# Adapter-activation transpose moved from TensorE to 32x32 VectorE transposes, with the residual and transposed-h buffers placed over dead input buffers

A Trainium2 kernel in raw Bass, reviewed for correctness before it was run.

## The reference

~~~python
import numpy as np
import jax
import jax.numpy as jnp
def _softmax(x, axis=-1):
    return jax.nn.softmax(x, axis=axis)
def _gelu(x):
    return jax.nn.gelu(x, approximate=True)
def _silu(x):
    return jax.nn.silu(x)
def _sigmoid(x):
    return jax.nn.sigmoid(x)
def _layernorm(x, axis=-1, eps=1e-05):
    m = jnp.mean(x, axis=axis, keepdims=True)
    v = jnp.var(x, axis=axis, keepdims=True)
    return (x - m) / jnp.sqrt(v + eps)
def _scatter_add(tgt, idx, src, axis=0):
    return tgt.at[idx].add(src)
def _segment_sum(src, seg, n):
    return jax.ops.segment_sum(src, seg, n)
kernel_name = 'mk_adaln_ffn_d1_seqx_r8_59cd53'
def setup_inputs(seed: int=0):
    np.random.seed(seed)
    _w = jnp.asarray
    def _rec_inputs():
        import jax
        import jax.numpy as jnp
        _rk = jax.random.key(seed)
        x = -0.000125 + 0.9999 * jax.random.normal(jax.random.fold_in(_rk, 1), (8, 128, 512), jnp.float32)
        _lenS = 128 - jax.random.randint(jax.random.fold_in(_rk, 7), (8,), 0, max(1, 128 // 4) + 1, jnp.int32)
        _lenS2 = 128 - jax.random.randint(jax.random.fold_in(_rk, 8), (8,), 0, max(1, 128 // 4) + 1, jnp.int32)
        itok_B_0_23 = jax.random.randint(jax.random.fold_in(_rk, 11), (8,), 0, 24, jnp.int32)
        return (x, itok_B_0_23)
    x, itok_B_0_23 = _rec_inputs()
    def _L0_cond_setup():
        import jax, jax.numpy as jnp
        import numpy as np
        R = 16
        ALPHA = 32
        SCALING = ALPHA / R
        SLOTS = 32
        IN_F = 512
        OUT_F = 512
        B, T = (8, 128)
        key = jax.random.key(seed)
        k1, k2, k3, k4, k5, k6 = jax.random.split(key, 6)
        x = jax.random.normal(k1, (B, T, IN_F), dtype=jnp.float32)
        adapter_mapping = jax.random.randint(k2, (B,), 0, SLOTS, dtype=jnp.int32)
        W = jax.random.normal(k3, (OUT_F, IN_F), dtype=jnp.float32) * 0.02
        b = jax.random.normal(k4, (OUT_F,), dtype=jnp.float32) * 0.02
        lora_As = jax.random.normal(k5, (SLOTS, IN_F, R), dtype=jnp.float32) * 0.02
        lora_Bs = jax.random.normal(k6, (SLOTS, R, OUT_F), dtype=jnp.float32) * 0.02
        return {'x': x, 'adapter_mapping': adapter_mapping, 'W': W, 'b': b, 'lora_As': lora_As, 'lora_Bs': lora_Bs}
    _L0_cond_all = _L0_cond_setup()
    _L0_cond_in = {k: v for k, v in _L0_cond_all.items() if k in ('W', 'b', 'lora_As', 'lora_Bs')}
    del _L0_cond_all
    def _L0_ffn_setup():
        import jax, jax.numpy as jnp
        import numpy as np
        NUM_EXPERTS = 8
        TOP_K = 2
        RANK = 16
        LORA_ALPHA = 32
        SCALING = LORA_ALPHA / RANK
        key = jax.random.key(seed)
        ks = jax.random.split(key, 6)
        B, S, D_IN, D_OUT = (4, 256, 512, 512)
        x = jax.random.normal(ks[0], (B, S, D_IN), dtype=jnp.float32)
        W_base = jax.random.normal(ks[1], (D_OUT, D_IN), dtype=jnp.float32) * 0.02
        b_base = jax.random.normal(ks[2], (D_OUT,), dtype=jnp.float32) * 0.02
        W_router = jax.random.normal(ks[3], (NUM_EXPERTS, D_IN), dtype=jnp.float32) * 0.02
        A = jax.random.normal(ks[4], (NUM_EXPERTS, RANK, D_IN), dtype=jnp.float32) * 0.02
        Bm = jax.random.normal(ks[5], (D_OUT, RANK), dtype=jnp.float32) * 0.02
        Bm = jnp.broadcast_to(Bm, (NUM_EXPERTS, D_OUT, RANK)) * jnp.arange(1, NUM_EXPERTS + 1, dtype=jnp.float32)[:, None, None] * 0.2
        return {'x': x, 'W_base': W_base, 'b_base': b_base, 'W_router': W_router, 'A': A, 'B': Bm}
    _L0_ffn_all = _L0_ffn_setup()
    _L0_ffn_in = {k: v for k, v in _L0_ffn_all.items() if k in ('W_base', 'b_base', 'W_router', 'A', 'B')}
    del _L0_ffn_all
    return {'x': x, 'itok_B_0_23': itok_B_0_23, 'L0_cond_W': _L0_cond_in['W'], 'L0_cond_b': _L0_cond_in['b'], 'L0_cond_lora_As': _L0_cond_in['lora_As'], 'L0_cond_lora_Bs': _L0_cond_in['lora_Bs'], 'L0_ffn_W_base': _L0_ffn_in['W_base'], 'L0_ffn_b_base': _L0_ffn_in['b_base'], 'L0_ffn_W_router': _L0_ffn_in['W_router'], 'L0_ffn_A': _L0_ffn_in['A'], 'L0_ffn_B': _L0_ffn_in['B']}
def reference(x, itok_B_0_23, L0_cond_W, L0_cond_b, L0_cond_lora_As, L0_cond_lora_Bs, L0_ffn_W_base, L0_ffn_b_base, L0_ffn_W_router, L0_ffn_A, L0_ffn_B):
    import jax
    import jax.numpy as jnp
    def _L0_cond_ref(x, adapter_mapping, W, b, lora_As, lora_Bs):
        import jax, jax.numpy as jnp
        import numpy as np
        R = 16
        ALPHA = 32
        SCALING = ALPHA / R
        SLOTS = 32
        IN_F = 512
        OUT_F = 512
        B, T = (8, 128)
        base_out = jnp.einsum('bti,oi->bto', x, W) + b
        A = lora_As[adapter_mapping]
        Bm = lora_Bs[adapter_mapping]
        lora_h = jnp.einsum('bti,bir->btr', x, A)
        lora_out = jnp.einsum('btr,bro->bto', lora_h, Bm)
        return base_out + lora_out * SCALING
    def _L0_ffn_ref(x, W_base, b_base, W_router, A, B):
        import jax, jax.numpy as jnp
        import numpy as np
        NUM_EXPERTS = 8
        TOP_K = 2
        RANK = 16
        LORA_ALPHA = 32
        SCALING = LORA_ALPHA / RANK
        bs, seq, d_in = x.shape
        T = bs * seq
        xf = x.reshape(T, d_in)
        base = xf @ W_base.T + b_base
        logits = xf @ W_router.T
        rw, sel = jax.lax.top_k(logits, TOP_K)
        rw = jax.nn.softmax(rw, axis=-1)
        onehot = jax.nn.one_hot(sel, NUM_EXPERTS, dtype=rw.dtype)
        w = jnp.einsum('tk,tke->te', rw, onehot)
        h = jnp.einsum('td,erd->ter', xf, A)
        lora = jnp.einsum('ter,te,eor->to', h, w, B) * SCALING
        return (base + lora).reshape(bs, seq, -1)
    x = x + _L0_ffn_ref(_L0_cond_ref(x, itok_B_0_23, L0_cond_W, L0_cond_b, L0_cond_lora_As, L0_cond_lora_Bs), L0_ffn_W_base, L0_ffn_b_base, L0_ffn_W_router, L0_ffn_A, L0_ffn_B)
    return x
_drawn_inputs = setup_inputs
def setup_inputs(seed=0):
    import zlib
    import numpy as np
    out = dict(_drawn_inputs(seed))
    spreads = {}
    factors = {'L0_cond_b': 5.398, 'L0_ffn_b_base': 2.906, 'L0_ffn_W_router': 2.826, 'L0_ffn_A': 7.18}
    for name, (base, spread) in spreads.items():
        noise = np.random.default_rng([zlib.crc32(name.encode()), seed]).standard_normal(out[name].shape)
        drawn = base * np.exp(spread * noise) if base else spread * noise
        out[name] = jnp.asarray(drawn.astype(out[name].dtype))
    for name, factor in factors.items():
        out[name] = (out[name] * factor).astype(out[name].dtype)
    return out
~~~

## The kernel before

This version passed the check below.

~~~python
from contextlib import ExitStack
import concourse.bass as bass
from concourse import mybir
F32 = mybir.dt.float32
F32R = mybir.dt.float32r
BF16 = mybir.dt.bfloat16
I32 = mybir.dt.int32
U32 = mybir.dt.uint32
ALU = mybir.AluOpType
ACT = mybir.ActivationFunctionType
P = 128
D = 512
KB = D // P
NB = 8
R = 16
NE = 8
SLOTS = 32
IDLE = 28
SCALING = 2.0
WC = D + NE + NE * R
PAIRS = NB // 2
PT = 2 * P
AHEAD = 4
CH = D + WC
CB = CH + 4
NT = NE + NE * R
QB = 280
QA = D - QB
WA = NT + QA
COLS = [slice(0, QB), slice(QB, WC)]
W0_PIECES = [slice(D - P, D + QB), slice(D + QB, CB), slice(0, D - P)]
HSTEP = P + R
LROW, HROW, CROW = 2 * R, 4 * R, 6 * R
GK = CROW + 2
AW = R + WA + R
T0 = 512 - P
PARTS = [(b, s) for b in range(NB - 2) for s in range(2)] + [(NB - 2, 1), (NB - 1, 1), (NB - 2, 0), (NB - 1, 0)]
def nth(b, s):
    return PARTS.index((b, s)) + 1
def build(nc, x, xn_in, w, tbl, idx, bbase, bt, out):
    with ExitStack() as ctx:
        def sb(name, shape, dt=F32):
            return ctx.enter_context(nc.sbuf_tensor(name, shape, dt))
        def sem(name):
            return ctx.enter_context(nc.semaphore(name))
        wt = sb("wt", [P, KB, CB])
        xt = sb("xt", [P, PAIRS, KB, PT])
        xn = sb("xn", [P, NB, D])
        ab = sb("ab", [P, NB, 2, KB, R])
        btt = sb("btt", [P, D])
        idx_sb = sb("idx_sb", [1, NB], I32)
        wt_hi = sb("wt_hi", [P, KB, CH], F32R)
        wt_lo = sb("wt_lo", [P, KB, CH], F32R)
        x_hi = sb("x_hi", [P, PAIRS, KB, PT], F32R)
        x_lo = sb("x_lo", [P, PAIRS, KB, PT], F32R)
        as_hl = sb("as_hl", [P, NB, KB, 2, R], F32R)
        bs_hi = sb("bs_hi", [P, KB, NB, R], F32R)
        bs_lo = sb("bs_lo", [P, KB, NB, R], F32R)
        bt_hi = sb("bt_hi", [P, D], F32R)
        bt_lo = sb("bt_lo", [P, D], F32R)
        am = sb("am", [P, KB, 2, AW], F32R)
        bm = sb("bm", [P, KB, 2, QB], F32R)
        g_hl = sb("g_hl", [P, 2, WC], F32R)
        g_st = sb("g_st", [P, PAIRS, WC], F32R)
        bsum = sb("bsum", [P, WC])
        bsum_hl = sb("bsum_hl", [P, 2, WC], F32R)
        h_stack = sb("h_stack", [P, PAIRS, 2 * HSTEP])
        h_t = sb("h_t", [P, PAIRS, 2, P], F32R)
        top = sb("top", [P, PAIRS, 2, 8])
        top_at = sb("top_at", [P, PAIRS, 2, 8], U32)
        onehot = sb("onehot", [P, PAIRS, 2, 2, NE])
        diff = sb("diff", [P, PAIRS, 2, 2])
        wk = sb("wk", [P, PAIRS, 2, 2])
        whot = sb("whot", [P, PAIRS, 2, 2, NE])
        we = sb("we", [P, PAIRS, 2, NE])
        hw = sb("hw", [P, PAIRS, 2, P])
        hw_hi = sb("hw_hi", [P, NB, P], F32R)
        hw_lo = sb("hw_lo", [P, NB, P], F32R)
        ident = sb("ident", [P, P])
        ones = sb("ones", [P, P])
        ones_r = sb("ones_r", [P, P], F32R)
        iota = sb("iota", [P, NE])
        ps = ctx.enter_context(nc.psum_tensor("ps", [P, 8, 512], F32))
        G_BANK, C_BANK = 0, 2
        def first_bank(p):
            return 0 if p % 2 else 4
        def a_bank(b):
            return ps[:, first_bank(b // 2) + b % 2, :]
        def b_bank(b):
            return ps[:, first_bank(b // 2) + 2 + b % 2, :]
        def rt_at(b):
            return 0 if b % 2 else R
        def a_scratch(p):
            n = first_bank(p)
            return ps[:, n:n + 2, T0:]
        def b_scratch(p):
            n = first_bank(p) + 2
            return ps[:, n:n + 2, T0:]
        def across(p, even, odd, width):
            at = first_bank(p) * 512 + even
            step = 512 + odd - even
            flat = ps[:].rearrange("p b c -> p (b c)")
            return flat[:, at:at + 2 * step].rearrange("p (t c) -> p t c", t=2)[:, :, 0:width]
        w0_in = [sem(f"w0_in{n}") for n in range(len(W0_PIECES))]
        w_in = [sem(f"w_in{k}") for k in range(KB)]
        idx_in = sem("idx_in")
        ab_in = sem("ab_in")
        x_in = [sem(f"x_in{p}") for p in range(PAIRS)]
        xn_in_done = [sem(f"xn_in{p}") for p in range(PAIRS)]
        bt_in = sem("bt_in")
        bbase_in = sem("bbase_in")
        bsum_zero = sem("bsum_zero")
        const = sem("const")
        id_zero = sem("id_zero")
        ones_rounded = sem("ones_rounded")
        w0_hi_done = sem("w0_hi_done")
        w_hi_done = sem("w_hi_done")
        wc_hi_done = sem("wc_hi_done")
        w_lo_done = sem("w_lo_done")
        wc_lo_done = sem("wc_lo_done")
        ab_hi_done = sem("ab_hi_done")
        bs_lo_done = sem("bs_lo_done")
        as_lo_done = sem("as_lo_done")
        bt_hi_done = sem("bt_hi_done")
        bt_lo_done = sem("bt_lo_done")
        x_hi_done = sem("x_hi_done")
        x_lo_done = sem("x_lo_done")
        m_done = sem("m_done")
        m_hi_done = sem("m_hi_done")
        m_lo_done = sem("m_lo_done")
        bsum_done = sem("bsum_done")
        bsum_hi_done = sem("bsum_hi_done")
        bsum_lo_done = sem("bsum_lo_done")
        g_done = sem("g_done")
        g_hi_done = sem("g_hi_done")
        g_lo_done = sem("g_lo_done")
        c_done = sem("c_done")
        c_hi_done = sem("c_hi_done")
        c_lo_done = sem("c_lo_done")
        gst_in = [sem(f"gst_in{p}") for p in range(PAIRS)]
        cst_in = sem("cst_in")
        as_put = sem("as_put")
        a_done = sem("a_done")
        stack_done = sem("stack_done")
        ht_ps = sem("ht_ps")
        ht_done = sem("ht_done")
        ht_lo_done = sem("ht_lo_done")
        slot_done = sem("slot_done")
        diff_done = sem("diff_done")
        share_done = sem("share_done")
        hw_done = sem("hw_done")
        hwt_ps = sem("hwt_ps")
        hw_hi_done = sem("hw_hi_done")
        hw_lo_done = sem("hw_lo_done")
        dve_step = sem("dve_step")
        f_done = sem("f_done")
        out_ready = sem("out_ready")
        out_written = sem("out_written")
        block = ctx.enter_context(nc.Block())
        @block.sync
        def _(sp):
            for n in (0, 2):
                sp.dma_start(wt[:, 0, W0_PIECES[n]], w[:, 0, W0_PIECES[n]]).then_inc(w0_in[n], 16)
            for k in range(1, KB - 1):
                sp.dma_start(wt[:, k, :], w[:, k, :]).then_inc(w_in[k], 16)
            sp.dma_start(wt[:, KB - 1, :], w[:, KB - 1, :]).then_inc(w_in[KB - 1], 16)
            sp.dma_start(xt[:, 0], x[:, 0]).then_inc(x_in[0], 16)
            sp.wait_ge(idx_in, 16)
            for b in range(NB):
                slot = sp.value_load(idx_sb[0:1, b:b + 1], min_val=0, max_val=SLOTS - 1)
                sp.dma_start(ab[:, b].rearrange("p c k r -> p (c k r)"),
                             tbl[bass.ds(slot, 1)].rearrange("s p n -> (s p) n")).then_inc(ab_in, 16)
            sp.dma_start(xt[:, 1], x[:, 1]).then_inc(x_in[1], 16)
            sp.dma_start(btt[:], bt).then_inc(bt_in, 16)
            for p in range(2, PAIRS):
                sp.dma_start(xt[:, p], x[:, p]).then_inc(x_in[p], 16)
            for p in range(PAIRS):
                rows = slice(2 * R * p, 2 * R * (p + 1))
                if p == 0:
                    sp.wait_ge(g_hi_done, 2)
                sp.dma_start(g_st[0:LROW, p, :].bitcast(F32),
                             g_hl[rows, 0, :].bitcast(F32)).then_inc(gst_in[p], 16)
                sp.dma_start(g_st[HROW:CROW, p, :].bitcast(F32),
                             g_hl[rows, 0, :].bitcast(F32)).then_inc(gst_in[p], 16)
                if p == 0:
                    sp.wait_ge(g_lo_done, 2)
                sp.dma_start(g_st[LROW:HROW, p, :].bitcast(F32),
                             g_hl[rows, 1, :].bitcast(F32)).then_inc(gst_in[p], 16)
                if p == 0:
                    sp.wait_ge(c_hi_done, 2)
                    sp.wait_ge(c_lo_done, 2)
                    for i in range(2):
                        sp.dma_start(g_st[CROW + i:CROW + i + 1, :, :].bitcast(F32),
                                     bsum_hl[0:1, i:i + 1, :].bitcast(F32).to_broadcast([1, PAIRS, WC])
                                     ).then_inc(cst_in, 16)
            for p in range(PAIRS):
                sp.dma_start(xn[:, 2 * p:2 * p + 2, :],
                             xn_in[2 * p:2 * p + 2].rearrange("b p c -> p b c")).then_inc(xn_in_done[p], 16)
            for b in range(NB - 2):
                sp.wait_ge(out_ready, nth(b, 1))
                sp.dma_start(out[b], xn[:, b, :]).then_inc(out_written, 16)
            sp.wait_ge(out_ready, nth(NB - 1, 1))
            sp.dma_start(out[NB - 1, :, QB:D], xn[:, NB - 1, QB:D]).then_inc(out_written, 16)
            sp.wait_ge(out_ready, nth(NB - 2, 0))
            sp.dma_start(out[NB - 2], xn[:, NB - 2, :]).then_inc(out_written, 16)
            sp.wait_ge(out_ready, nth(NB - 1, 0))
            sp.dma_start(out[NB - 1, :, 0:QB], xn[:, NB - 1, 0:QB]).then_inc(out_written, 16)
            sp.wait_ge(out_written, 16 * (NB + 1))
        @block.gpsimd
        def _(pool):
            nc.gpsimd.memset(bsum[:], 0.0).then_inc(bsum_zero, 1)
            nc.gpsimd.memset(ident[:], 0.0).then_inc(id_zero, 1)
            nc.gpsimd.memset(ones[:], 1.0).then_inc(const, 1)
            nc.gpsimd.memset(h_stack[:], 0.0).then_inc(id_zero, 1)
            pool.wait_ge(id_zero, 2)
            nc.gpsimd.affine_select(out=ident[:], in_=ident[:], compare_op=ALU.not_equal, fill=1.0, base=0,
                                    pattern=[[-1, P]], channel_multiplier=1).then_inc(const, 1)
            for t in range(2):
                nc.gpsimd.memset(h_stack[:, :, t * P + CROW:t * P + GK], 1.0 / SCALING).then_inc(const, 1)
            nc.gpsimd.iota(iota[:], pattern=[[1, NE]], base=0, channel_multiplier=0,
                           allow_small_or_imprecise_dtypes=True).then_inc(const, 1)
            pool.wait_ge(const, 1)
            nc.gpsimd.tensor_copy(ones_r[:], ones[:]).then_inc(ones_rounded, 1)
            def x_split(p, n):
                pool.wait_ge(x_hi_done, 2 * p + n + 1)
                k = slice(2 * n, 2 * n + 2)
                nc.gpsimd.tensor_tensor(x_lo[:, p, k, :], xt[:, p, k, :], x_hi[:, p, k, :].bitcast(F32),
                                        ALU.subtract).then_inc(x_lo_done, 1)
            def put_adapter(b):
                if b >= 2:
                    pool.wait_ge(a_done, b - 1)
                at = AW - R if b % 2 else 0
                nc.gpsimd.tensor_copy(am[:, :, :, at:at + R], as_hl[:, b].bitcast(F32)).then_inc(as_put, 1)
            pool.wait_ge(bs_lo_done, 1)
            pool.wait_ge(ab_hi_done, 2)
            nc.gpsimd.tensor_tensor(as_hl[:, :, :, 1, :], ab[:, :, 0], as_hl[:, :, :, 0, :].bitcast(F32),
                                    ALU.subtract).then_inc(as_lo_done, 1)
            pool.wait_ge(as_lo_done, 1)
            put_adapter(0)
            put_adapter(1)
            for p in range(2):
                for n in range(2):
                    x_split(p, n)
            put_adapter(2)
            x_split(2, 0)
            put_adapter(3)
            x_split(2, 1)
            put_adapter(4)
            x_split(3, 0)
            put_adapter(5)
            x_split(3, 1)
            put_adapter(6)
            put_adapter(7)
        @block.scalar
        def _(act):
            def hi(dst, src):
                return nc.scalar.activation(dst, src, ACT.Copy)
            act.dma_start(idx_sb[:], idx).then_inc(idx_in, 16)
            act.dma_start(wt[:, 0, W0_PIECES[1]], w[:, 0, W0_PIECES[1]]).then_inc(w0_in[1], 16)
            act.wait_ge(bsum_zero, 1)
            act.dma_start(bsum[0:1, :], bbase).then_inc(bbase_in, 16)
            act.wait_ge(w0_in[0], 16)
            hi(wt_hi[:, 0, D:D + QB], wt[:, 0, D:D + QB]).then_inc(wc_hi_done, 1)
            act.wait_ge(w0_in[1], 16)
            hi(wt_hi[:, 0, D + QB:CH], wt[:, 0, D + QB:CH]).then_inc(wc_hi_done, 1)
            def w_high(k):
                act.wait_ge(w_in[k], 16)
                hi(wt_hi[:, k, D:CH], wt[:, k, D:CH]).then_inc(wc_hi_done, 1)
                hi(wt_hi[:, k, 0:D], wt[:, k, 0:D]).then_inc(w_hi_done, 1)
            def x_high(p):
                act.wait_ge(x_in[p], 16)
                for k in range(0, KB, 2):
                    hi(x_hi[:, p, k:k + 2, :], xt[:, p, k:k + 2, :]).then_inc(x_hi_done, 1)
            w_high(1)
            w_high(2)
            w_high(3)
            x_high(0)
            act.wait_ge(ab_in, 16 * NB)
            hi(bs_hi[:].rearrange("p k b r -> p b k r"), ab[:, :, 1]).then_inc(ab_hi_done, 1)
            hi(as_hl[:, :, :, 0, :], ab[:, :, 0]).then_inc(ab_hi_done, 1)
            act.wait_ge(bsum_done, KB)
            hi(bsum_hl[:, 0], bsum[:]).then_inc(bsum_hi_done, 1)
            for i in range(KB):
                act.wait_ge(m_done, i + 1)
                hi(bm[:, i, 0, :], ps[:, 2 * i, 0:QB]).then_inc(m_hi_done, 1)
                hi(am[:, i, 0, R:R + WA], ps[:, 2 * i + 1, 0:WA]).then_inc(m_hi_done, 1)
            x_high(1)
            act.wait_ge(bt_in, 16)
            nc.scalar.activation(bt_hi[:], btt[:], ACT.Copy, scale=SCALING).then_inc(bt_hi_done, 1)
            act.wait_ge(g_done, 1)
            for s, c in enumerate(COLS):
                hi(g_hl[:, 0, c], ps[:, G_BANK + s, 0:c.stop - c.start]).then_inc(g_hi_done, 1)
            act.wait_ge(c_done, 1)
            for s, c in enumerate(COLS):
                hi(bsum_hl[0:1, 0, c], ps[0:1, C_BANK + s, 0:c.stop - c.start]).then_inc(c_hi_done, 1)
            x_high(2)
            x_high(3)
            def stack_t(p):
                act.wait_ge(ht_ps, p + 1)
                nc.scalar.activation(h_t[0:GK, p], b_scratch(p)[0:GK], ACT.Copy,
                                     scale=SCALING).then_inc(ht_done, 1)
            def shares(p):
                act.wait_ge(diff_done, p + 1)
                nc.scalar.activation(wk[:, p], diff[:, p], ACT.Sigmoid).then_inc(share_done, 1)
            def weighted_hi(p):
                act.wait_ge(hwt_ps, p + 1)
                hi(hw_hi[:, 2 * p:2 * p + 2, :], a_scratch(p)).then_inc(hw_hi_done, 1)
            for p in range(PAIRS):
                stack_t(p)
                shares(p)
                weighted_hi(p)
        @block.vector
        def _(dve):
            steps = [0]
            def link(ins):
                steps[0] += 1
                ins.then_inc(dve_step, 1)
                dve.wait_ge(dve_step, steps[0])
            def lo(dst, src, high):
                return nc.vector.tensor_tensor(dst, src, high.bitcast(F32), ALU.subtract)
            for n, c in ((0, slice(D - P, D)), (2, slice(0, D - P))):
                dve.wait_ge(w0_in[n], 16)
                nc.vector.tensor_copy(wt_hi[:, 0, c], wt[:, 0, c]).then_inc(w0_hi_done, 1)
            def bias_sum(k):
                if k > 0:
                    dve.wait_ge(bsum_done, k)
                nc.vector.scalar_tensor_tensor(out=bsum[:], in0=wt[:, k, D:CH], scalar=wt[:, k, CH:CH + 1],
                                               in1=bsum[:], op0=ALU.mult, op1=ALU.add).then_inc(bsum_done, 1)
            for s, c in enumerate(COLS):
                dve.wait_ge(wc_hi_done, s + 1)
                c = slice(D + c.start, D + c.stop)
                lo(wt_lo[:, 0, c], wt[:, 0, c], wt_hi[:, 0, c]).then_inc(wc_lo_done, 1)
            dve.wait_ge(w0_hi_done, 2)
            lo(wt_lo[:, 0, 0:D], wt[:, 0, 0:D], wt_hi[:, 0, 0:D]).then_inc(w_lo_done, 1)
            for k in range(1, KB):
                dve.wait_ge(wc_hi_done, k + 2)
                lo(wt_lo[:, k, D:CH], wt[:, k, D:CH], wt_hi[:, k, D:CH]).then_inc(wc_lo_done, 1)
                dve.wait_ge(w_hi_done, k)
                lo(wt_lo[:, k, 0:D], wt[:, k, 0:D], wt_hi[:, k, 0:D]).then_inc(w_lo_done, 1)
                if k == 1:
                    dve.wait_ge(bbase_in, 16)
                bias_sum(k - 1)
            bias_sum(KB - 1)
            dve.wait_ge(ab_hi_done, 1)
            lo(bs_lo[:].rearrange("p k b r -> p b k r"), ab[:, :, 1],
               bs_hi[:].rearrange("p k b r -> p b k r")).then_inc(bs_lo_done, 1)
            for i in range(KB):
                if i == 2:
                    dve.wait_ge(bsum_hi_done, 1)
                    lo(bsum_hl[:, 1], bsum[:], bsum_hl[:, 0]).then_inc(bsum_lo_done, 1)
                dve.wait_ge(m_hi_done, 2 * i + 1)
                lo(bm[:, i, 1, :], ps[:, 2 * i, 0:QB], bm[:, i, 0, :]).then_inc(m_lo_done, 1)
                dve.wait_ge(m_hi_done, 2 * i + 2)
                lo(am[:, i, 1, R:R + WA], ps[:, 2 * i + 1, 0:WA], am[:, i, 0, R:R + WA]).then_inc(m_lo_done, 1)
            for s, c in enumerate(COLS):
                dve.wait_ge(g_hi_done, s + 1)
                lo(g_hl[:, 1, c], ps[:, G_BANK + s, 0:c.stop - c.start], g_hl[:, 0, c]).then_inc(g_lo_done, 1)
            for s, c in enumerate(COLS):
                dve.wait_ge(c_hi_done, s + 1)
                lo(bsum_hl[0:1, 1, c], ps[0:1, C_BANK + s, 0:c.stop - c.start],
                   bsum_hl[0:1, 0, c]).then_inc(c_lo_done, 1)
            dve.wait_ge(bt_hi_done, 1)
            nc.vector.scalar_tensor_tensor(out=bt_lo[:], in0=btt[:], scalar=SCALING, in1=bt_hi[:].bitcast(F32),
                                           op0=ALU.mult, op1=ALU.subtract).then_inc(bt_lo_done, 1)
            def stack(p):
                copies = h_stack[:, p].rearrange("p (t c) -> p t c", t=2)[:, :, 0:CROW]
                dve.wait_ge(a_done, 2 * p + 2)
                if p == 0:
                    dve.wait_ge(const, 5)
                nc.vector.tensor_copy(
                    copies.rearrange("p t (l c) -> p t l c", l=3)[:, :, :, 0:R],
                    across(p, 0, WA, R)[:, :, None, :].to_broadcast([P, 2, 3, R])).then_inc(stack_done, 1)
            def split(p):
                rows = slice(HROW, CROW)
                dve.wait_ge(ht_done, p + 1)
                nc.vector.scalar_tensor_tensor(
                    out=h_t[rows, p], in0=b_scratch(p)[rows], scalar=SCALING,
                    in1=h_t[rows, p].bitcast(F32), op0=ALU.mult, op1=ALU.subtract).then_inc(ht_lo_done, 1)
            def choose(p):
                logits = [a_bank(2 * p + t)[:, rt_at(t):rt_at(t) + NE] for t in range(2)]
                dve.wait_ge(slot_done, p + 1)
                for t in range(2):
                    link(nc.vector.max(top[:, p, t, :], logits[t]))
                nc.vector.tensor_tensor(diff[:, p], top[:, p, :, 0:2], top[:, p, :, 1::-1],
                                        ALU.subtract).then_inc(diff_done, 1)
                for t in range(2):
                    link(nc.vector.max_index(top_at[:, p, t, :], top[:, p, t, :], logits[t]))
                link(nc.vector.tensor_tensor(
                    onehot[:, p], iota[:, None, None, :].to_broadcast([P, 2, 2, NE]),
                    top_at[:, p, :, 0:2, None].to_broadcast([P, 2, 2, NE]), ALU.is_equal))
            def weigh(p):
                dve.wait_ge(share_done, p + 1)
                link(nc.vector.tensor_tensor(whot[:, p], onehot[:, p],
                                             wk[:, p, :, :, None].to_broadcast([P, 2, 2, NE]), ALU.mult))
                link(nc.vector.tensor_tensor(we[:, p], whot[:, p, :, 0, :], whot[:, p, :, 1, :], ALU.add))
                nc.vector.tensor_tensor(
                    hw[:, p].rearrange("p t (e r) -> p t e r", e=NE),
                    across(p, R + NE, NE, P).rearrange("p t (e r) -> p t e r", e=NE),
                    we[:, p, :, :, None].to_broadcast([P, 2, NE, R]), ALU.mult).then_inc(hw_done, 1)
            def weighted_lo(p):
                dve.wait_ge(hw_hi_done, p + 1)
                lo(hw_lo[:, 2 * p:2 * p + 2, :], a_scratch(p), hw_hi[:, 2 * p:2 * p + 2, :]).then_inc(hw_lo_done, 1)
            def finish(b, s):
                if nth(b, s) % 4 == 1:
                    dve.wait_ge(xn_in_done[b // 2], 16)
                at = rt_at(b) + NT
                c, src = ((slice(0, QB), b_bank(b)[:, 0:QB]), (slice(QB, D), a_bank(b)[:, at:at + QA]))[s]
                dve.wait_ge(f_done, nth(b, s))
                nc.vector.tensor_tensor(xn[:, b, c], src, xn[:, b, c], ALU.add).then_inc(out_ready, 1)
            def finish_block(b):
                finish(b, 0)
                finish(b, 1)
            stack(0)
            split(0)
            choose(0)
            weigh(0)
            stack(1)
            weighted_lo(0)
            split(1)
            choose(1)
            finish_block(0)
            weigh(1)
            finish_block(1)
            weighted_lo(1)
            stack(2)
            finish_block(2)
            split(2)
            finish_block(3)
            choose(2)
            weigh(2)
            stack(3)
            weighted_lo(2)
            split(3)
            choose(3)
            weigh(3)
            finish_block(4)
            weighted_lo(3)
            finish_block(5)
            finish(6, 1)
            finish(7, 1)
            finish(6, 0)
            finish(7, 0)
        @block.tensor
        def _(pe):
            mm = nc.tensor.matmul
            one = nc.const_aps.tensor(1.0, [P, P], BF16)
            for _ in range(IDLE):
                mm(ps[:, 7, 0:P], one, one, start=True, stop=True)
            def m_part(k, i, s, a, c, first=False, last=False):
                cols = COLS[s]
                return mm(ps[:, 2 * i + s, 0:cols.stop - cols.start], a[:, k, i * P:(i + 1) * P],
                          c[:, k, D + cols.start:D + cols.stop], start=first, stop=last)
            for k in range(KB - 1):
                if k == 0:
                    for s in range(2):
                        pe.wait_ge(wc_hi_done, s + 1)
                        for n, group in enumerate(((3,), (0, 1, 2))):
                            pe.wait_ge(w0_hi_done, n + 1)
                            for i in group:
                                m_part(k, i, s, wt_hi, wt_hi, first=True)
                else:
                    pe.wait_ge(w_hi_done, k)
                    pe.wait_ge(wc_hi_done, k + 2)
                    for s in range(2):
                        for i in range(KB):
                            m_part(k, i, s, wt_hi, wt_hi)
                pe.wait_ge(wc_lo_done, k + 2)
                for s in range(2):
                    for i in range(KB):
                        m_part(k, i, s, wt_hi, wt_lo)
                pe.wait_ge(w_lo_done, k + 1)
                for s in range(2):
                    for i in range(KB):
                        m_part(k, i, s, wt_lo, wt_hi)
            k = KB - 1
            pe.wait_ge(w_hi_done, KB - 1)
            pe.wait_ge(wc_hi_done, KB + 1)
            pe.wait_ge(wc_lo_done, KB + 1)
            pe.wait_ge(w_lo_done, KB)
            for i in range(KB):
                for s in range(2):
                    m_part(k, i, s, wt_hi, wt_hi)
                    m_part(k, i, s, wt_hi, wt_lo)
                    last = m_part(k, i, s, wt_lo, wt_hi, last=True)
                last.then_inc(m_done, 1)
            pe.wait_ge(ab_hi_done, 1)
            pe.wait_ge(bs_lo_done, 1)
            pe.wait_ge(m_lo_done, 2)
            for s, c in enumerate(COLS):
                for k in range(KB):
                    for n, (a, v) in enumerate(((bs_hi, wt_hi), (bs_hi, wt_lo), (bs_lo, wt_hi))):
                        last = mm(ps[:, G_BANK + s, 0:c.stop - c.start], a[:, k].rearrange("p b r -> p (b r)"),
                                  v[:, k, D + c.start:D + c.stop],
                                  start=(k == 0 and n == 0), stop=(k == KB - 1 and n == 2))
            last.then_inc(g_done, 1)
            pe.wait_ge(ones_rounded, 1)
            pe.wait_ge(bsum_hi_done, 1)
            pe.wait_ge(bsum_lo_done, 1)
            pe.wait_ge(m_lo_done, 4)
            for s, c in enumerate(COLS):
                for i in range(2):
                    last = mm(ps[:, C_BANK + s, 0:c.stop - c.start], ones_r[:], bsum_hl[:, i, c],
                              start=(i == 0), stop=(i == 1))
            last.then_inc(c_done, 1)
            def routed(b, rows=range(KB)):
                if b == 0:
                    pe.wait_ge(m_lo_done, 2 * KB)
                if b == 2:
                    pe.wait_ge(g_lo_done, 2)
                if rows[0] == 0:
                    if b % 2 == 0:
                        pe.wait_ge(x_hi_done, b + 2)
                        pe.wait_ge(x_lo_done, b + 2)
                    if b >= AHEAD:
                        pe.wait_ge(out_ready, nth(b - AHEAD, 1))
                    pe.wait_ge(as_put, b + 1)
                at = R if b % 2 else 0
                p, tok = b // 2, slice((b % 2) * P, (b % 2 + 1) * P)
                for i in rows:
                    for n, (v, level) in enumerate(((x_hi, 0), (x_hi, 1), (x_lo, 0))):
                        last = mm(a_bank(b)[:, 0:R + WA], v[:, p, i, tok], am[:, i, level, at:at + R + WA],
                                  start=(i == 0 and n == 0), stop=False, skip_group_check=True)
                if rows[-1] == KB - 1:
                    last.then_inc(a_done, 1)
            def plain(b):
                pe.wait_ge(ht_lo_done, b // 2 + 1)
                p, tok = b // 2, slice((b % 2) * P, (b % 2 + 1) * P)
                for i in range(KB):
                    for n, (v, level) in enumerate(((x_hi, 0), (x_hi, 1), (x_lo, 0))):
                        mm(b_bank(b)[:, 0:QB], v[:, p, i, tok], bm[:, i, level, :],
                           start=(i == 0 and n == 0), stop=False, skip_group_check=True)
            def stack_transpose(p):
                if p == 0:
                    pe.wait_ge(const, 2)
                if p == 1:
                    pe.wait_ge(c_lo_done, 2)
                pe.wait_ge(stack_done, p + 1)
                for t in range(2):
                    last = mm(b_bank(2 * p + t)[0:GK, T0:], h_stack[:, p, t * P:t * P + GK], ident[:],
                              is_transpose=True, start=True, stop=True, skip_group_check=True)
                last.then_inc(ht_ps, 1)
            def slots_routed(p):
                if p == 0:
                    pe.wait_ge(cst_in, 32)
                pe.wait_ge(ht_lo_done, p + 1)
                pe.wait_ge(gst_in[p], 48)
                for t in range(2):
                    at = rt_at(t)
                    last = mm(a_bank(2 * p + t)[:, at:at + WA], h_t[0:GK, p, t, :], g_st[0:GK, p, QB:WC],
                              start=False, stop=False, skip_group_check=True)
                last.then_inc(slot_done, 1)
            def slots_plain(b):
                mm(b_bank(b)[:, 0:QB], h_t[0:GK, b // 2, b % 2, :], g_st[0:GK, b // 2, 0:QB],
                   start=False, stop=False, skip_group_check=True)
            def weighted_transpose(p):
                pe.wait_ge(hw_done, p + 1)
                for t in range(2):
                    last = mm(a_bank(2 * p + t)[:, T0:], hw[:, p, t, :], ident[:],
                              is_transpose=True, start=False, stop=False, skip_group_check=True)
                last.then_inc(hwt_ps, 1)
            def experts(b, s):
                if b == 0 and s == 0:
                    pe.wait_ge(bt_hi_done, 1)
                    pe.wait_ge(bt_lo_done, 1)
                pe.wait_ge(hw_lo_done, b // 2 + 1)
                at = rt_at(b) + NT
                dst, c = ((b_bank(b)[:, 0:QB], slice(0, QB)), (a_bank(b)[:, at:at + QA], slice(QB, D)))[s]
                for n, (v, m) in enumerate(((hw_hi, bt_hi), (hw_hi, bt_lo), (hw_lo, bt_hi))):
                    last = mm(dst, v[:, b, :], m[:, c], start=False, stop=(n == 2), skip_group_check=True)
                last.then_inc(f_done, 1)
            def experts_block(b):
                experts(b, 0)
                experts(b, 1)
            routed(0)
            routed(1)
            routed(2, range(0, 2))
            stack_transpose(0)
            routed(2, range(2, KB))
            slots_routed(0)
            routed(3)
            plain(0)
            weighted_transpose(0)
            stack_transpose(1)
            plain(1)
            slots_plain(0)
            slots_plain(1)
            slots_routed(1)
            experts_block(0)
            experts_block(1)
            plain(2)
            plain(3)
            slots_plain(2)
            slots_plain(3)
            routed(4)
            weighted_transpose(1)
            routed(5)
            experts_block(2)
            stack_transpose(2)
            experts_block(3)
            routed(6, range(0, 2))
            slots_routed(2)
            routed(6, range(2, KB))
            routed(7)
            weighted_transpose(2)
            stack_transpose(3)
            plain(4)
            slots_routed(3)
            plain(5)
            slots_plain(4)
            slots_plain(5)
            experts_block(4)
            experts_block(5)
            weighted_transpose(3)
            plain(6)
            experts(6, 1)
            experts(7, 1)
            slots_plain(6)
            experts(6, 0)
            plain(7)
            slots_plain(7)
            experts(7, 0)
def kernel(**inputs):
    import numpy as np
    import concourse.bacc as bacc
    from concourse.bass_utils import run_bass_kernel_spmd
    def a(name):
        return np.asarray(inputs[name])
    def blocks(m):
        return m.reshape(m.shape[0] // P, P, m.shape[1]).transpose(1, 0, 2)
    x = a("x").reshape(PAIRS, PT, KB, P).transpose(3, 0, 2, 1)
    wb, b_base = a("L0_ffn_W_base"), a("L0_ffn_b_base")
    wc = np.concatenate([wb[:QB], a("L0_ffn_W_router"), a("L0_ffn_A").reshape(NE * R, D), wb[QB:]])
    bias = np.repeat(a("L0_cond_b").reshape(KB, P).T[:, :, None], CB - CH, axis=2)
    w = np.concatenate([blocks(a("L0_cond_W")), blocks(wc.T), bias], axis=2)
    by_slot = [m.reshape(SLOTS, KB, P, R).transpose(0, 2, 1, 3).reshape(SLOTS, P, KB * R)
               for m in (a("L0_cond_lora_As"), a("L0_cond_lora_Bs").transpose(0, 2, 1))]
    arrays = {
        "x_t": x,
        "x_n": a("x"),
        "w_chunks": w,
        "adapters": np.concatenate(by_slot, axis=2),
        "slots": a("itok_B_0_23").reshape(1, NB),
        "b_base": np.concatenate([b_base[:QB], np.zeros(NT, b_base.dtype), b_base[QB:]]).reshape(1, WC),
        "b_t": a("L0_ffn_B").transpose(0, 2, 1).reshape(NE * R, D),
    }
    arrays = {k: np.ascontiguousarray(v) for k, v in arrays.items()}
    nc = bacc.Bacc("TRN2", target_bir_lowering=False, num_devices=1)
    args = [nc.dram_tensor(k, v.shape, mybir.dt.from_np(v.dtype), kind="ExternalInput").ap()
            for k, v in arrays.items()]
    args.append(nc.dram_tensor("out_n", (NB, P, D), F32, kind="ExternalOutput").ap())
    build(nc, *args)
    got = run_bass_kernel_spmd(nc, [arrays], core_ids=[0]).results[0]["out_n"]
    return np.asarray(got)
~~~

## The change

The change drops the stacked copy and TensorE transpose that turned each sample's LoRA activations. VectorE now transposes 32-column windows of the routed bank straight into SBUF, and a per-partition scale `mine` keeps the 16 rows of the sample and zeroes its neighbour's. The row layout that `g_st` expects is unchanged, so the slot matmuls stay as they were. To save SBUF, `xn` becomes a view of `xt` and `h_tr` a view of `ab`, with waits for the last readers of each.

~~~diff
--- before.py
+++ after.py
@@ -28,10 +28,10 @@
 QA = D - QB
 WA = NT + QA
 COLS = [slice(0, QB), slice(QB, WC)]
 W0_PIECES = [slice(D - P, D + QB), slice(D + QB, CB), slice(0, D - P)]
-HSTEP = P + R
-LROW, HROW, CROW = 2 * R, 4 * R, 6 * R
+Q = 32
+LROW, HROW, CROW = Q, 2 * Q, 3 * Q
 GK = CROW + 2
 AW = R + WA + R
 T0 = 512 - P
 PARTS = [(b, s) for b in range(NB - 2) for s in range(2)] + [(NB - 2, 1), (NB - 1, 1), (NB - 2, 0), (NB - 1, 0)]
@@ -44,9 +44,9 @@
         def sem(name):
             return ctx.enter_context(nc.semaphore(name))
         wt = sb("wt", [P, KB, CB])
         xt = sb("xt", [P, PAIRS, KB, PT])
-        xn = sb("xn", [P, NB, D])
+        xn = xt[:].rearrange("p a k t -> p (a k t)").rearrange("p (b c) -> p b c", b=NB)
         ab = sb("ab", [P, NB, 2, KB, R])
         btt = sb("btt", [P, D])
         idx_sb = sb("idx_sb", [1, NB], I32)
         wt_hi = sb("wt_hi", [P, KB, CH], F32R)
@@ -60,13 +60,13 @@
         bt_lo = sb("bt_lo", [P, D], F32R)
         am = sb("am", [P, KB, 2, AW], F32R)
         bm = sb("bm", [P, KB, 2, QB], F32R)
         g_hl = sb("g_hl", [P, 2, WC], F32R)
-        g_st = sb("g_st", [P, PAIRS, WC], F32R)
+        g_st = sb("g_st", [GK, PAIRS, WC], F32R)
         bsum = sb("bsum", [P, WC])
         bsum_hl = sb("bsum_hl", [P, 2, WC], F32R)
-        h_stack = sb("h_stack", [P, PAIRS, 2 * HSTEP])
-        h_t = sb("h_t", [P, PAIRS, 2, P], F32R)
+        h_tr = ab[:].rearrange("p b l k r -> p (b l k r)").rearrange("p (b c) -> p b c", b=NB)[0:Q]
+        h_t = sb("h_t", [GK, NB, P], F32R)
         top = sb("top", [P, PAIRS, 2, 8])
         top_at = sb("top_at", [P, PAIRS, 2, 8], U32)
         onehot = sb("onehot", [P, PAIRS, 2, 2, NE])
         diff = sb("diff", [P, PAIRS, 2, 2])
@@ -76,8 +76,9 @@
         hw = sb("hw", [P, PAIRS, 2, P])
         hw_hi = sb("hw_hi", [P, NB, P], F32R)
         hw_lo = sb("hw_lo", [P, NB, P], F32R)
         ident = sb("ident", [P, P])
+        mine = sb("mine", [Q, 2])
         ones = sb("ones", [P, P])
         ones_r = sb("ones_r", [P, P], F32R)
         iota = sb("iota", [P, NE])
         ps = ctx.enter_context(nc.psum_tensor("ps", [P, 8, 512], F32))
@@ -91,11 +92,8 @@
         def rt_at(b):
             return 0 if b % 2 else R
         def a_scratch(p):
             n = first_bank(p)
-            return ps[:, n:n + 2, T0:]
-        def b_scratch(p):
-            n = first_bank(p) + 2
             return ps[:, n:n + 2, T0:]
         def across(p, even, odd, width):
             at = first_bank(p) * 512 + even
             step = 512 + odd - even
@@ -137,13 +135,14 @@
         c_done = sem("c_done")
         c_hi_done = sem("c_hi_done")
         c_lo_done = sem("c_lo_done")
         gst_in = [sem(f"gst_in{p}") for p in range(PAIRS)]
+        mine_done = sem("mine_done")
+        ht_ones = sem("ht_ones")
         cst_in = sem("cst_in")
         as_put = sem("as_put")
         a_done = sem("a_done")
-        stack_done = sem("stack_done")
-        ht_ps = sem("ht_ps")
+        turned = sem("turned")
         ht_done = sem("ht_done")
         ht_lo_done = sem("ht_lo_done")
         slot_done = sem("slot_done")
         diff_done = sem("diff_done")
@@ -193,8 +192,9 @@
                         sp.dma_start(g_st[CROW + i:CROW + i + 1, :, :].bitcast(F32),
                                      bsum_hl[0:1, i:i + 1, :].bitcast(F32).to_broadcast([1, PAIRS, WC])
                                      ).then_inc(cst_in, 16)
             for p in range(PAIRS):
+                sp.wait_ge(x_lo_done, 2 * p + 2)
                 sp.dma_start(xn[:, 2 * p:2 * p + 2, :],
                              xn_in[2 * p:2 * p + 2].rearrange("b p c -> p b c")).then_inc(xn_in_done[p], 16)
             for b in range(NB - 2):
                 sp.wait_ge(out_ready, nth(b, 1))
@@ -210,18 +210,23 @@
         def _(pool):
             nc.gpsimd.memset(bsum[:], 0.0).then_inc(bsum_zero, 1)
             nc.gpsimd.memset(ident[:], 0.0).then_inc(id_zero, 1)
             nc.gpsimd.memset(ones[:], 1.0).then_inc(const, 1)
-            nc.gpsimd.memset(h_stack[:], 0.0).then_inc(id_zero, 1)
-            pool.wait_ge(id_zero, 2)
+            pool.wait_ge(id_zero, 1)
             nc.gpsimd.affine_select(out=ident[:], in_=ident[:], compare_op=ALU.not_equal, fill=1.0, base=0,
                                     pattern=[[-1, P]], channel_multiplier=1).then_inc(const, 1)
-            for t in range(2):
-                nc.gpsimd.memset(h_stack[:, :, t * P + CROW:t * P + GK], 1.0 / SCALING).then_inc(const, 1)
             nc.gpsimd.iota(iota[:], pattern=[[1, NE]], base=0, channel_multiplier=0,
                            allow_small_or_imprecise_dtypes=True).then_inc(const, 1)
             pool.wait_ge(const, 1)
             nc.gpsimd.tensor_copy(ones_r[:], ones[:]).then_inc(ones_rounded, 1)
+            pool.wait_ge(ones_rounded, 1)
+            nc.gpsimd.memset(h_t[CROW:GK].bitcast(F32), 1.0).then_inc(ht_ones, 1)
+            pool.wait_ge(ht_ones, 1)
+            nc.gpsimd.memset(mine[:, 0:1], 0.0).then_inc(mine_done, 1)
+            nc.gpsimd.memset(mine[:, 1:2], SCALING).then_inc(mine_done, 1)
+            pool.wait_ge(mine_done, 2)
+            nc.gpsimd.memset(mine[0:R, 0:1], SCALING).then_inc(mine_done, 1)
+            nc.gpsimd.memset(mine[0:R, 1:2], 0.0).then_inc(mine_done, 1)
             def x_split(p, n):
                 pool.wait_ge(x_hi_done, 2 * p + n + 1)
                 k = slice(2 * n, 2 * n + 2)
                 nc.gpsimd.tensor_tensor(x_lo[:, p, k, :], xt[:, p, k, :], x_hi[:, p, k, :].bitcast(F32),
@@ -294,20 +299,25 @@
             for s, c in enumerate(COLS):
                 hi(bsum_hl[0:1, 0, c], ps[0:1, C_BANK + s, 0:c.stop - c.start]).then_inc(c_hi_done, 1)
             x_high(2)
             x_high(3)
-            def stack_t(p):
-                act.wait_ge(ht_ps, p + 1)
-                nc.scalar.activation(h_t[0:GK, p], b_scratch(p)[0:GK], ACT.Copy,
-                                     scale=SCALING).then_inc(ht_done, 1)
+            def turned_hi(p):
+                if p == 0:
+                    act.wait_ge(mine_done, 4)
+                for t in range(2):
+                    b = 2 * p + t
+                    act.wait_ge(turned, 4 * b + 4)
+                    for at in (0, LROW):
+                        nc.scalar.activation(h_t[at:at + Q, b], h_tr[:, b], ACT.Copy,
+                                             scale=mine[:, t:t + 1]).then_inc(ht_done, 1)
             def shares(p):
                 act.wait_ge(diff_done, p + 1)
                 nc.scalar.activation(wk[:, p], diff[:, p], ACT.Sigmoid).then_inc(share_done, 1)
             def weighted_hi(p):
                 act.wait_ge(hwt_ps, p + 1)
                 hi(hw_hi[:, 2 * p:2 * p + 2, :], a_scratch(p)).then_inc(hw_hi_done, 1)
             for p in range(PAIRS):
-                stack_t(p)
+                turned_hi(p)
                 shares(p)
                 weighted_hi(p)
         @block.vector
         def _(dve):
@@ -361,22 +371,27 @@
                    bsum_hl[0:1, 0, c]).then_inc(c_lo_done, 1)
             dve.wait_ge(bt_hi_done, 1)
             nc.vector.scalar_tensor_tensor(out=bt_lo[:], in0=btt[:], scalar=SCALING, in1=bt_hi[:].bitcast(F32),
                                            op0=ALU.mult, op1=ALU.subtract).then_inc(bt_lo_done, 1)
-            def stack(p):
-                copies = h_stack[:, p].rearrange("p (t c) -> p t c", t=2)[:, :, 0:CROW]
+            def turn(p):
                 dve.wait_ge(a_done, 2 * p + 2)
                 if p == 0:
-                    dve.wait_ge(const, 5)
-                nc.vector.tensor_copy(
-                    copies.rearrange("p t (l c) -> p t l c", l=3)[:, :, :, 0:R],
-                    across(p, 0, WA, R)[:, :, None, :].to_broadcast([P, 2, 3, R])).then_inc(stack_done, 1)
+                    dve.wait_ge(as_lo_done, 1)
+                for t in range(2):
+                    at = WA - R if t else 0
+                    for q in range(0, P, Q):
+                        nc.vector.transpose(h_tr[:, 2 * p + t, q:q + Q],
+                                            a_bank(2 * p + t)[q:q + Q, at:at + Q]).then_inc(turned, 1)
             def split(p):
-                rows = slice(HROW, CROW)
-                dve.wait_ge(ht_done, p + 1)
-                nc.vector.scalar_tensor_tensor(
-                    out=h_t[rows, p], in0=b_scratch(p)[rows], scalar=SCALING,
-                    in1=h_t[rows, p].bitcast(F32), op0=ALU.mult, op1=ALU.subtract).then_inc(ht_lo_done, 1)
+                if p == 0:
+                    dve.wait_ge(mine_done, 4)
+                dve.wait_ge(turned, 8 * p + 8)
+                for t in range(2):
+                    b = 2 * p + t
+                    dve.wait_ge(ht_done, 2 * b + 1)
+                    nc.vector.scalar_tensor_tensor(
+                        out=h_t[HROW:CROW, b], in0=h_tr[:, b], scalar=mine[:, t:t + 1],
+                        in1=h_t[0:Q, b].bitcast(F32), op0=ALU.mult, op1=ALU.subtract).then_inc(ht_lo_done, 1)
             def choose(p):
                 logits = [a_bank(2 * p + t)[:, rt_at(t):rt_at(t) + NE] for t in range(2)]
                 dve.wait_ge(slot_done, p + 1)
                 for t in range(2):
@@ -409,27 +424,27 @@
                 nc.vector.tensor_tensor(xn[:, b, c], src, xn[:, b, c], ALU.add).then_inc(out_ready, 1)
             def finish_block(b):
                 finish(b, 0)
                 finish(b, 1)
-            stack(0)
+            turn(0)
             split(0)
             choose(0)
             weigh(0)
-            stack(1)
+            turn(1)
             weighted_lo(0)
             split(1)
             choose(1)
             finish_block(0)
             weigh(1)
             finish_block(1)
             weighted_lo(1)
-            stack(2)
+            turn(2)
             finish_block(2)
             split(2)
             finish_block(3)
             choose(2)
             weigh(2)
-            stack(3)
+            turn(3)
             weighted_lo(2)
             split(3)
             choose(3)
             weigh(3)
@@ -506,8 +521,9 @@
                 if b == 0:
                     pe.wait_ge(m_lo_done, 2 * KB)
                 if b == 2:
                     pe.wait_ge(g_lo_done, 2)
+                    pe.wait_ge(c_lo_done, 2)
                 if rows[0] == 0:
                     if b % 2 == 0:
                         pe.wait_ge(x_hi_done, b + 2)
                         pe.wait_ge(x_lo_done, b + 2)
@@ -522,38 +538,31 @@
                                   start=(i == 0 and n == 0), stop=False, skip_group_check=True)
                 if rows[-1] == KB - 1:
                     last.then_inc(a_done, 1)
             def plain(b):
-                pe.wait_ge(ht_lo_done, b // 2 + 1)
                 p, tok = b // 2, slice((b % 2) * P, (b % 2 + 1) * P)
                 for i in range(KB):
                     for n, (v, level) in enumerate(((x_hi, 0), (x_hi, 1), (x_lo, 0))):
                         mm(b_bank(b)[:, 0:QB], v[:, p, i, tok], bm[:, i, level, :],
                            start=(i == 0 and n == 0), stop=False, skip_group_check=True)
-            def stack_transpose(p):
-                if p == 0:
-                    pe.wait_ge(const, 2)
-                if p == 1:
-                    pe.wait_ge(c_lo_done, 2)
-                pe.wait_ge(stack_done, p + 1)
-                for t in range(2):
-                    last = mm(b_bank(2 * p + t)[0:GK, T0:], h_stack[:, p, t * P:t * P + GK], ident[:],
-                              is_transpose=True, start=True, stop=True, skip_group_check=True)
-                last.then_inc(ht_ps, 1)
             def slots_routed(p):
                 if p == 0:
                     pe.wait_ge(cst_in, 32)
-                pe.wait_ge(ht_lo_done, p + 1)
+                    pe.wait_ge(ht_ones, 1)
                 pe.wait_ge(gst_in[p], 48)
                 for t in range(2):
-                    at = rt_at(t)
-                    last = mm(a_bank(2 * p + t)[:, at:at + WA], h_t[0:GK, p, t, :], g_st[0:GK, p, QB:WC],
+                    b, at = 2 * p + t, rt_at(t)
+                    pe.wait_ge(ht_done, 2 * b + 2)
+                    pe.wait_ge(ht_lo_done, b + 1)
+                    last = mm(a_bank(b)[:, at:at + WA], h_t[:, b, :], g_st[:, p, QB:WC],
                               start=False, stop=False, skip_group_check=True)
                 last.then_inc(slot_done, 1)
             def slots_plain(b):
-                mm(b_bank(b)[:, 0:QB], h_t[0:GK, b // 2, b % 2, :], g_st[0:GK, b // 2, 0:QB],
+                mm(b_bank(b)[:, 0:QB], h_t[:, b, :], g_st[:, b // 2, 0:QB],
                    start=False, stop=False, skip_group_check=True)
             def weighted_transpose(p):
+                if p == 0:
+                    pe.wait_ge(const, 2)
                 pe.wait_ge(hw_done, p + 1)
                 for t in range(2):
                     last = mm(a_bank(2 * p + t)[:, T0:], hw[:, p, t, :], ident[:],
                               is_transpose=True, start=False, stop=False, skip_group_check=True)
@@ -573,15 +582,13 @@
                 experts(b, 1)
             routed(0)
             routed(1)
             routed(2, range(0, 2))
-            stack_transpose(0)
             routed(2, range(2, KB))
             slots_routed(0)
             routed(3)
             plain(0)
             weighted_transpose(0)
-            stack_transpose(1)
             plain(1)
             slots_plain(0)
             slots_plain(1)
             slots_routed(1)
@@ -594,16 +601,14 @@
             routed(4)
             weighted_transpose(1)
             routed(5)
             experts_block(2)
-            stack_transpose(2)
             experts_block(3)
             routed(6, range(0, 2))
             slots_routed(2)
             routed(6, range(2, KB))
             routed(7)
             weighted_transpose(2)
-            stack_transpose(3)
             plain(4)
             slots_routed(3)
             plain(5)
             slots_plain(4)
~~~

## The check

The check is the build for the chip, then a run in the instruction-level simulator with its race detector on. The run must end, and the outputs must be finite and agree with the reference within bounds. The ways it can end:

A. it passes
B. a data race: two accesses to the same memory (SBUF, PSUM or DRAM) that nothing orders, a PSUM bank conflict among them
C. a semaphore race: a wait that different increments can meet, or an increment or clear that is not ordered with a wait and can change what the wait sees
D. deadlock or hang: instructions wait on each other for ever, whether the build finds the cycle, the simulator stops, or the run times out
E. NaN or inf turns up in an output or on the way
F. wrong values: finite, but they differ from the reference by more than the check allows
G. a read of memory that was never written or still holds another tile's data, or an access out of bounds
H. the build refuses the kernel: no space, an operand or instruction that the hardware rules do not allow, or a check of the builder such as low-precision accumulation
I. the chip stops the program with an error

## The review, before the run

**Window and mask (safe).** An even sample's bank holds h in columns 0:16 and routed data in 16:384. An odd one holds routed data in 0:368 and h in 368:384. `at = WA - R if t else 0` gives windows 0:32 and 352:384, so h lands in `h_tr` rows 0:16 or 16:32. `mine` column 0 ends as 2.0 on rows 0:16 and 0 elsewhere, and column 1 is the reverse. `pool.wait_ge(mine_done, 2)` orders the overwrites. Rows 0:16 and 16:32 match the even and odd halves of `rows = slice(2 * R * p, ...)` in `g_st`. The masked values are finite PSUM results, so zero times them is zero.

**Row groups (safe).** `h_t` holds hi, hi, lo, and ones in rows 96:98. `g_st` holds hi, lo, hi, and the bias hi and lo. All 98 rows of both are written before use. The ones are now 1.0 because the scale of 2 no longer passes over them.

**`h_tr` over `ab` (safe).** `as_lo_done` follows the pool's waits on `bs_lo_done` and `ab_hi_done` 2, so every reader of `ab` is finished before `turn(0)`. Each sample has its own slice and nothing is reused.

**`xn` over `xt` (safe).** Pair p is 1024 elements in both views. `sp.wait_ge(x_lo_done, 2 * p + 2)` follows both pool reads, and each of those waited for its ACT read. The last of these waits needs `put_adapter(5)`, hence `a_done` 4, which needs no output. There is no cycle.

**Semaphore counts (safe).**
- `turned` rises 4 per sample; ACT waits 4b+4 and DVE waits 8p+8.
- `ht_done` rises 2 per sample; `split` waits 2b+1 and PE waits 2b+2.
- `ht_lo_done` rises once per sample; PE waits b+1.
- Each has one producing engine, whose increments are in program order.

**PSUM (safe).**
- `slots_routed` accumulates over columns the transposes read, but waits on `ht_done` and `ht_lo_done`, both downstream of `turned`.
- `plain` lost its wait together with the scratch it protected.
- For reuse, `routed(4..7)` wait on `out_ready` 2, 4, 6, 8, ahead of `plain(4..7)` on PE.
- Banks 6 and 7 are covered by `m_lo_done` 8. Banks 2 and 3 are covered by the `c_lo_done` wait moved into `routed(2)`.
- `turn(1)` and `turn(3)` read banks 0 and 1 while PE writes 4 to 7. `turn(2)` reads 4 and 5 while PE is on 0 to 3.

**Deadlock (safe).** Walked in order for all four pairs: turn, `turned_hi`, split, slots, choose, `shares`, weigh, `weighted_transpose`, `weighted_hi`, `weighted_lo`. Each wait is met by work already reachable on the other engine.

**Operand rules (likely safe).** The Trainium skill's VectorE page says the inputs of a `scalar_tensor_tensor` must share a start partition. `h_tr`, `mine` and `h_t[0:Q]` all start at 0. Outputs start at 0, 32, 64 or 96. VectorE may read fp32 PSUM, and its transpose works in 32x32 blocks.

**Least trust.**
- `nc.gpsimd.memset(h_t[CROW:GK].bitcast(F32), 1.0)` fills an F32R matmul operand through an F32 view, whereas `ones_r` is made by a rounding copy. `g_st` is already filled through F32 views by DMA, and 1.0 needs no rounding, so a refusal looks unlikely.
- `iota` lost its direct wait (`const` 5). DVE now sees it through `as_lo_done` and `mine_done` 4, which later instructions of the same pool queue raise. In-order completion on that queue, which the counted `const` waits already assume, closes it.

**Numerics (safe).** The scale is exact (2 or 0), so the hi/lo split keeps its earlier precision.

Chances: A 0.77, B 0.07, C 0.02, D 0.02, E 0.01, F 0.03, G 0.02, H 0.05, I 0.01.

Forecast: A

## The result

The version passed the check.

## An earlier try

An earlier version of this change failed with a data race:

~~~text
RaceCondition: Serialization hazard (Pool instruction with Q7 core 6 writing SBUF partitions 96-111 then Pool instruction with Q7 core 0 writing SBUF partitions 96-111): the earlier instruction is Pool instruction #11 and engine Pool is only synchronized with Pool instructions through #7 when the current instruction issues; two Q7 cores both reading, or both writing, the same 16 SBUF partitions at the same time can corrupt data and hang the Pool engine (seen on trn2 hardware). Make the Pool engine wait for the earlier instruction's completion before it issues the current one.
Earlier instruction:
I-231 :  PL TensorCopy wait:S[const]>=1 out=[dt.float32r@ones_r_set:[[128, 128], [1, 128]]] in=[dt.float32@ones_set:[[128, 128], [1, 128]]]  update:S[ones_rounded]++1
Current instruction:
I-232 :  PL Memset out=[dt.float32@h_t_set+98304:[[1024, 2], [1, 1024]]] mode=Const constant=1065353216  update:S[ht_ones]++1
~~~

From that version to this one:

~~~diff
--- before.py
+++ after.py
@@ -218,7 +218,9 @@
                            allow_small_or_imprecise_dtypes=True).then_inc(const, 1)
             pool.wait_ge(const, 1)
             nc.gpsimd.tensor_copy(ones_r[:], ones[:]).then_inc(ones_rounded, 1)
+            pool.wait_ge(ones_rounded, 1)
             nc.gpsimd.memset(h_t[CROW:GK].bitcast(F32), 1.0).then_inc(ht_ones, 1)
+            pool.wait_ge(ht_ones, 1)
             nc.gpsimd.memset(mine[:, 0:1], 0.0).then_inc(mine_done, 1)
             nc.gpsimd.memset(mine[:, 1:2], SCALING).then_inc(mine_done, 1)
             pool.wait_ge(mine_done, 2)
~~~

## Why

The version passed, and the earlier try shows one place that fails without its waits.

**Pool writes on partitions 96 to 111.** `nc.gpsimd.memset(h_t[CROW:GK].bitcast(F32), 1.0)` starts at partition 96. In the tool's message (`h_t_set+98304`, rows of 1024) Q7 core 0 performs this write. The copy just before it, `tensor_copy(ones_r[:], ones[:])`, covers all 128 partitions, and core 6 writes 96 to 111 there. Two cores write in the same group of 16 partitions, and program order does not hold one back for the other. The Trainium skill's GPSIMD reference likewise says that consecutive Pool instructions are no barrier between the cores. The try without a wait failed on exactly this pair. `pool.wait_ge(ones_rounded, 1)` orders it here.

The added `pool.wait_ge(ht_ones, 1)` orders the memset before later full-width Pool work such as the `as_hl` subtraction, where 96 to 111 belong to core 6 again. The two waits arrived together, so the runs do not show whether the second is needed. The later wait on `mine_done` 2 might have covered it; not run.

**The mask.** The full-column memsets of `mine` are followed by `pool.wait_ge(mine_done, 2)` before rows 0:16 are rewritten. ACT and DVE wait for 4. A wait for 2 would let a reader meet the first values: column 0 all zero, column 1 all 2.0 (not run).

**Views over inputs.** `h_tr` covers partitions 0:32 of `ab`. `dve.wait_ge(as_lo_done, 1)` comes after the pool's waits on `bs_lo_done` 1 and `ab_hi_done` 2, so all four readers of `ab` are done. `xn` covers `xt`, and pair p is 1024 elements per partition in both. `sp.wait_ge(x_lo_done, 2 * p + 2)` stands for two pool reads, each issued after its ACT read. Waiting for 2p+1 would leave the second half open to the DMA (not run).

**PSUM.** An even sample's window is columns 0:32 and an odd one's is 352:384. `slots_routed` later writes 16:384 or 0:368, overlapping both. It waits on `ht_done` and `ht_lo_done`. `split` waits for `turned` at 8p+8 before raising `ht_lo_done`, so all eight transposes of the pair are finished.

`plain` could drop its wait because the TensorE scratch in its banks is gone. The moved `c_lo_done` wait protects banks 2 and 3 before `plain(2)`. It has a second cover: `slots_routed(0)` waits on `cst_in` 32, and those DMAs are issued only after `sp.wait_ge(c_lo_done, 2)`.

**Deadlock.** The third and fourth `xn` loads sit behind `x_lo_done` 6 and 8. Those need at most `a_done` 4, by way of `put_adapter(5)`. `routed(3)` raises it without needing any output.

**Values.** The masked rows hold finite PSUM data, so zero times them is zero. The bias rows are now 1.0 because the factor 2 no longer passes over them. Keeping `1.0 / SCALING` would have halved the bias (not run).

**iota.** DVE no longer waits on `const` 5. Later pool increments stand in for it, and the race detector accepted that.

Apart from the two added Pool waits, no run leaves any of these parts out, so the other explanations rest on reading the code plus the pass.

## On a chip

Nothing shown ran this version on a chip, so real timing and the silicon's float32r rounding stay open. The Pool hazard matters there: the tool message says it was seen on trn2 hardware, and the Trainium skill's page on the GPSIMD engine reports stale cross-core reads measured on trn2.

## The review in hindsight

The forecast was right. The orderings it traced for the `ab` and `xt` views, the semaphore counts and the PSUM windows agree with the pass, and they carried the call.

There is one real flaw. Under "Least trust" the review names `nc.gpsimd.memset(h_t[CROW:GK].bitcast(F32), 1.0)`, but only asks whether filling an F32R operand through an F32 view might be refused. It never asks how this write stands to its Pool neighbours, and it does not mention `pool.wait_ge(ones_rounded, 1)` or `pool.wait_ge(ht_ones, 1)`. The earlier try shows that this order was a fragile point.

The code gave a clue. This is the first Pool instruction whose output starts away from partition 0, and it sits between two waits that serve no visible data dependency: `ones_r` is not an input of the memset. A wait without a data reason deserves an explanation. The exact core assignment, core 0 serving partition 96, comes only from the tool message. The fixed mapping of core k to partitions 16k to 16k+15 would have put the write on core 6 and hidden the conflict.

The `iota` argument, that later increments of the same pool queue cover it, was accepted by the detector.

## What to carry to other kernels

When a GpSimd instruction starts at a partition other than 0, check which Q7 cores serve it against the Pool instructions before and after it. Two cores both reading, or both writing, the same 16 partitions need a completion wait or an explicit drain between them even when the tensors differ and no data passes. When a buffer becomes a view of a dead input, list every reader of the old contents, on every engine, and find the wait that covers each of them.
